# A change to a kernel

A Trainium2 kernel in raw Bass. Each change is traced through the code before it is run; then its result is given, and at the end why.

## The inputs

The reference program's inputs, by name, type and shape:

~~~text
x: float32 [4, 512, 512]
ctx_2048: float32 [4, 64, 512]
mask_BxS2_ik0: int32 [4, 64]
g_xattn: float32 [1]
g_ffn: float32 [1]
L0_xattn_Wq: float32 [512, 512]
L0_xattn_bq: float32 [512]
L0_xattn_Wk: float32 [512, 512]
L0_xattn_bk: float32 [512]
L0_xattn_Wv: float32 [512, 512]
L0_xattn_bv: float32 [512]
L0_xattn_Wo: float32 [512, 512]
L0_xattn_bo: float32 [512]
L0_xattn_ln_gamma: float32 [512]
L0_xattn_ln_beta: float32 [512]
L0_xattn_residual_scale: float32 []
L0_ffn_gate_weight: float32 [8, 512]
L0_ffn_gate_up_proj: float32 [8, 2048, 512]
L0_ffn_down_proj: float32 [8, 512, 1024]
~~~

## The kernel

This version passes the check below. Parts that the changes do not touch are left out, as marked.

~~~python
import concourse.bass as bass
from concourse import mybir
from contextlib import ExitStack
ALU = mybir.AluOpType
ACT = mybir.ActivationFunctionType
AX = mybir.AxisListType
F32 = mybir.dt.float32
F32R = mybir.dt.float32r
I32 = mybir.dt.int32
F16 = mybir.dt.float16
P = 128
H = 512
KC = H // P
NB = 4
S = 512
TT = S // P
NT = NB * TT
TOK = NB * S
T = 64
CT = (NB + 1) * T
NH, HD = 16, 32
PAIRS = NH // 2
E = 8
# ... lines 24 to 29 left out
MAXT = TOK * TOPK // P + E - 1
V_ORDER = (3, 0, 1, 2)
SLOTT = MAXT + 3
EPS = 1e-5
INV_SCALE = float(HD) ** -0.5
CLIP = 50.0 / INV_SCALE
NEG_BIG = -3.0e38
# ... lines 37 to 43 stand in the diff
            return scope.enter_context(nc.sbuf_tensor(name, shape, dt))
        def sem(name):
            return st.enter_context(nc.semaphore(name))
        bank = [st.enter_context(nc.psum_tensor(f"bank{i}", [P, 512], F32)) for i in range(8)]
        h_dram = nc.dram_tensor("h_rows", [TOK + P, HW], F32).ap()
        h_rows = h_dram.rearrange("(n p) d -> n p d", p=P)[:, :, 0:H]
        h_cw = h_dram.rearrange("(n p) d -> p n d", p=P)[:, 0:NT, H:HW]
        pad_cw = h_dram.rearrange("(n p) d -> n p d", p=P)[NT][:, H:HW]
        out_rows = out.rearrange("(n p) d -> n p d", p=P)
# ... lines 53 to 60 stand in the diff
        w_nxt = sb("w_nxt", [P, 1])
        tile_tab = sb("tile_tab", [P, SLOTT, 4], I32)
        n_tiles = sb("n_tiles", [P, 4], I32)
# ... lines 64 to 73 left out
        pa = ExitStack()
        o_un = sb("o_un", [P, KC, S], F32, pa)
        sc = sb("sc", [P, 2, S], F32, pa)
# ... lines 77 to 97 stand in the diff
        k_all = sb("k_all", [P, KC, NB * T], F32, pa)
        crs = ExitStack()
        c_raw = sb("c_raw", [P, KC, CT], F32, crs)
        crs.close()
        v_all = sb("v_all", [P, NB + 1, H], F32, pa)
        kbd_hi = sb("kbd_hi", [P, KC, P], F32R, pa)
# ... lines 104 to 108 left out
        bo_two = sb("bo_two", [P, H], F32R, pa)
        bsel = sb("bsel", [P, 2, KC, 4, HD], F32R, pa)
        ones_s = sb("ones_s", [LO_ROW + NH, KC, 4, HD], F32, pa)
        den = sb("den", [LO_ROW + NH, S // 2], F32, pa)
        rden = sb("rden", [LO_ROW + NH, S // 2], F32, pa)
        r_two = sb("r_two", [P, S // 2], F32R, pa)
# ... lines 115 to 123 stand in the diff
        rs_a = sb("rs_a", [P, TT], F32, pa)
        mn_a = sb("mn_a", [P, TT], F32, pa)
        nm_a = sb("nm_a", [P, TT], F32, pa)
# ... lines 127 to 187 left out
        def f32(ap):
            return ap.bitcast(F32)
        wload = [sem(f"attn_weights{w}_loaded") for w in range(4)]
        cload, xload, rload, crload, setup = (sem(n) for n in
            ("constants_loaded", "x_loaded", "residual_loaded", "context_loaded", "pool_setup"))
        gates_ready, w_hi_done, w_lo_done = sem("gates_ready"), sem("attn_w_hi"), sem("attn_w_lo")
        dset, row_load = sem("vector_setup"), sem("bias_rows_loaded")
# ... lines 195 to 199 left out
        c_h, c_l, kv_mm, kv_sb, k_h, k_l, v_h, v_l = (sem(n) for n in
            ("context_hi", "context_lo", "kv_product", "kv_biased", "k_hi_placed", "k_lo_placed",
             "v_hi_placed", "v_lo_placed"))
        q_mm, q_h, q_l = sem("q_product"), sem("q_hi_done"), sem("q_lo_done")
# ... lines 204 to 214 left out
        bo_done = sem("delta_bias_split")
        h_tr, h_ev, lg_mm, lg_done = (sem(n) for n in ("h_transposed", "h_evacuated", "logits_product", "logits_done"))
        x1_store = [sem(f"x1_tile{t}_stored") for t in range(TT)]
        h_store = [sem(f"h_tile{t}_stored") for t in range(TT)]
        pad_store = sem("pad_rows_stored")
# ... lines 220 to 232 left out
        def product3(eng, psum, a_hi, a_lo, b_hi, b_lo, n=KC, first=True, last=True):
            for k in range(n):
                for j, (a, b) in enumerate(((a_hi, b_hi), (a_hi, b_lo), (a_lo, b_hi))):
                    mm = eng.matmul(psum, a(k), b(k), start=(first and k == 0 and j == 0),
                                    stop=(last and k == n - 1 and j == 2))
            return mm
        k_bank = (bank[0], bank[1], bank[6], bank[7])
# ... lines 240 to 246 stand in the diff
            v = v_all[g * T:g * T + T, bass.ds(n + 1 - g, 1), :].rearrange("p o (m a d) -> p (o m) a d", m=KC, a=4)
            return v[:, :, 2 * q + g, :]
        def plain(eng):
# ... lines 250 to 258 stand in the diff
                    wk_load[k - 1] if k else wload[0], 16)
            sp.dma_start(raw[:, 1, :], w_attn[1]).then_inc(wload[1], 16)
            sp.dma_start(xs[:, :, :], x_b[0]).then_inc(xload, 16)
# ... lines 262 to 267 stand in the diff
                    sp.dma_start(out_rows[n * TT + t], xr[:, t, :]).then_inc(x1_store[t], 16)
                    sp.wait_ge(h_done, n * TT + t + 1)
                    sp.dma_start(h_rows[n * TT + t], dh[:, t, :]).then_inc(h_store[t], 16)
            def batch(b, back):
                sp.wait_ge(hs_done, b * TT + TT)
                sp.dma_start(xs[:, :, :], x_b[b + 1]).then_inc(xload, 16)
                if back:
# ... lines 275 to 280 stand in the diff
                batch(b, True)
            stores(LAST - 1)
            sp.wait_ge(o_l, NT)
            sp.wait_ge(o_l2, KC)
            sp.wait_ge(e_l, NB * PAIRS)
            for p in range(2):
                sp.dma_start(raw[:, p, :], w_exp[0, p]).then_inc(raw_in[p], 16)
            sp.wait_ge(d_mm, NT)
            for p in range(2, GU):
                sp.dma_start(raw[:, p, :], w_exp[0, p]).then_inc(raw_in[p], 16)
            stores(LAST)
            for t in range(TT):
                sp.wait_ge(x1_store[t], 16 * (NB + 1))
                sp.wait_ge(h_store[t], 16 * (NB + 1))
            sp.wait_ge(lg_done, TT + NT)
            for p in range(GU, GU + DH):
                sp.dma_start(raw[:, p, :], w_exp[0, p]).then_inc(raw_in[p], 16)
            sp.wait_ge(cw_ready, 1)
            sp.dma_start(h_cw, cw[:, :, :]).then_inc(cw_store, 16)
            sp.wait_ge(gath, 16)
            with sp.Fori(1, E) as e:
                for p in range(GU):
                    sp.wait_ge(gu_split, (e - 1) * GU + p + 1)
                    sp.dma_start(raw[:, p, :], w_exp[e, p]).then_inc(raw_in[p], 16)
                for p in range(DH):
                    sp.wait_ge(dn_split, (e - 1) * DH + p + 1)
                    sp.dma_start(raw[:, GU + p, :], w_exp[e, GU + p]).then_inc(raw_in[GU + p], 16)
        @block.vector
        def _(dve):
            dve.sem_inc(hd_l, 2)
            dve.sem_inc(lg_done, TT)
            dve.wait_ge(crload, 16)
            dve.wait_ge(c_h, 1)
            dve.tensor_tensor(c_lo[:, :, :], c_raw[:, :, :], f32(c_hi[:, :, :]), ALU.subtract).then_inc(c_l, 1)
            def split_weight(w):
                hi, lo = (a.rearrange("p k n -> p (k n)") for a in weight_halves[w])
                dve.wait_ge(w_hi_done, w)
                if w == 3:
                    dve.scalar_tensor_tensor(out=lo, in0=raw[:, w, :], scalar=tg[:, 2:3], in1=f32(hi),
                                             op0=ALU.mult, op1=ALU.subtract).then_inc(w_lo_done, 1)
                else:
                    dve.tensor_tensor(lo, raw[:, w, :], f32(hi), ALU.subtract).then_inc(w_lo_done, 1)
            def ln_statistics(n, tiles=range(TT)):
# ... lines 324 to 337 left out
                dve.tensor_scalar(ve_a[:, :], mv_a[:, :, 1], EPS, None, ALU.add).then_inc(ln_var, 1)
            def x_low(n, k):
                dve.wait_ge(xt_h, n * KC + k + 1)
                dve.tensor_tensor(xt_lo[:, k, :], bank[k % 2][:, :], f32(xt_hi[:, k, :]),
                                  ALU.subtract).then_inc(xt_l, 1)
            def q_low(n, m):
                dve.wait_ge(q_h, n * KC + m + 1)
                dve.scalar_tensor_tensor(out=q_lo[:, m, :], in0=bank[2 + m % 2][:, :], scalar=bcol[:, 0, m:m + 1],
                                         in1=f32(q_hi[:, m, :]), op0=ALU.add, op1=ALU.subtract).then_inc(q_l, 1)
            def k_low(n):
                for g in range(4):
# ... lines 349 to 351 left out
                    dve.tensor_tensor(kbd_lo[r, :, c], k_all[r, :, bass.ds(n * T, T)], f32(kbd_hi[r, :, c]),
                                      ALU.subtract).then_inc(k_l, 1)
            def v_low(n):
                for i in range(4):
                    q, g = i // 2, i % 2
                    r = slice(g * T, g * T + T)
                    dve.wait_ge(v_h, n * 4 + i + 1)
                    dve.tensor_tensor(vbd_lo[r, :, q, 2 * q + g, :], v_heads(n, q, g),
# ... lines 360 to 365 stand in the diff
                dve.wait_ge(r_h, n + 1)
                dve.tensor_tensor(r_two[2 * LO_ROW:3 * LO_ROW + NH, :], rden[:, :], f32(r_two[0:LO_ROW + NH, :]),
                                  ALU.subtract).then_inc(r_l, 1)
            def normalise(n, m):
                dve.wait_ge(r_mm, n * KC + m + 1)
                dve.wait_ge(o_ev, n * KC + m + 1)
                dve.tensor_tensor(o_un[:, m, :], bank[m % 2][:, :], o_un[:, m, :], ALU.mult).then_inc(o_nd, 1)
            def update_and_residual(n, u, r, last=False):
                delta = None if u is None else tail_bank[u] if last else bank[2 + u % 2]
                if r is not None:
                    dve.wait_ge(dgam, n * TT + r + 1)
                    dve.wait_ge(drstd, n * TT + r + 1)
                    if last:
                        dve.wait_ge(last_xb, r + 1)
                        dve.wait_ge(x1_store[r], 16 * NB)
                    else:
                        dve.wait_ge(xb_done, n * TT + r + 1)
                    dve.scalar_tensor_tensor(out=xr[:, r, :], in0=dh[:, r, :], scalar=rs[:, r:r + 1],
                                             in1=(xs if last else xr)[:, r, :],
                                             op0=ALU.mult, op1=ALU.add).then_inc(x1_done, 1)
# ... lines 386 to 394 left out
                if r is not None:
                    dve.wait_ge(hmean, n * TT + r + 1)
                    dve.tensor_scalar(veh[:, r:r + 1], mvh[:, r, 1:2], EPS, None, ALU.add).then_inc(hvar, 1)
                if u is not None:
# ... lines 399 to 402 left out
                    dve.tensor_scalar(ve[:, u:u + 1], mv[:, u, 1:2], EPS, None, ALU.add).then_inc(dvar, 1)
                    dve.wait_ge(h_store[u], (n + 1) * 16)
                    if last:
                        dve.wait_ge(h_tr, (n - 1) * TT + u + 1)
                    dve.scalar_tensor_tensor(out=dh[:, u, :], in0=delta[:, :], scalar=mv[:, u, 0:1],
                                             in1=rows[:, 2, :], op0=ALU.subtract, op1=ALU.mult).then_inc(dgam, 1)
# ... lines 409 to 412 left out
            def clip(b, s, first=False):
                dve.wait_ge(s_mm, b * PAIRS + s + 1)
                if not first:
# ... lines 416 to 433 stand in the diff
                if front and back:
                    x_low(b + 1, 0)
# ... lines 436 to 438 left out
                if front:
# ... lines 440 to 457 left out
                if front:
                    v_low(b + 1)
                    q_low(b + 1, 2)
                    q_low(b + 1, 3)
            for k in range(KC):
                dve.wait_ge(wk_h, k + 1)
                dve.tensor_tensor(wk_lo[:, k, :], raw[:, 0, k * H:(k + 1) * H], f32(wk_hi[:, k, :]),
# ... lines 465 to 471 stand in the diff
            for m in range(KC):
                kb = dve.tensor_scalar(k_all[:, m, :], k_bank[m][:, 0:NB * T], bcol[:, 1, m:m + 1], None, ALU.add)
# ... lines 474 to 484 stand in the diff
            x_low(0, 1)
# ... lines 486 to 495 stand in the diff
            dve.wait_ge(dset, 3)
# ... lines 497 to 515 stand in the diff
                    dve.wait_ge(r_mm, LAST * KC + m + 1)
                    dve.wait_ge(o_ev, NT)
                dve.tensor_tensor(o_un[:, m, cols], tail_bank[m][:, cols], o_un[:, m, cols], ALU.mult).then_inc(o_nd, 1)
            def first_half_low(m):
                dve.wait_ge(o_h, LAST * KC + m + 1)
                dve.tensor_tensor(o_lo[:, m, 0:S // 2], o_un[:, m, 0:S // 2], f32(o_hi[:, m, 0:S // 2]),
                                  ALU.subtract).then_inc(o_l, 1)
# ... lines 523 to 548 left out
            def split_lo(dst, hi, p, done):
                dve.tensor_tensor(dst.rearrange("p k n -> p (k n)"), raw[:, p, :],
                                  f32(hi.rearrange("p k n -> p (k n)")), ALU.subtract).then_inc(done, 1)
# ... lines 552 to 555 left out
            def link(ins):
                step[0] += 1
                ins.then_inc(rt, 1)
# ... lines 559 to 638 left out
            with dve.Fori(0, used) as g:
# ... lines 640 to 642 left out
                def hidden_lo(p):
                    dve.wait_ge(hd_h, g * GU + p + 1)
                    dve.tensor_tensor(hd_lo[:, 2 * p:2 * p + 2, :].rearrange("p k n -> p (k n)"),
                                      bank[4 + p % 2][:, 0:256],
                                      f32(hd_hi[:, 2 * p:2 * p + 2, :].rearrange("p k n -> p (k n)")),
                                      ALU.subtract).then_inc(hd_l, 1)
# ... lines 649 to 656 left out
                for p in range(GU):
                    dve.wait_ge(silu_done, g * GU + p + 1)
                    dve.tensor_tensor(hid[:, p, :], silu[:, p, :], bank[p][:, 256:512], ALU.mult).then_inc(hid_done, 1)
# ... lines 660 to 670 left out
                dve.tensor_tensor(gt_lo[:, :, :].rearrange("p k n -> p (k n)"), bank[6][:, :],
                                  f32(gt_hi[:, :, :].rearrange("p k n -> p (k n)")), ALU.subtract).then_inc(gt_l, 1)
# ... lines 673 to 676 left out
        def _(pool):
            pool.memset(ident[:, :], 0.0).then_inc(setup, 1)
            pool.wait_ge(setup, 1)
            pool.affine_select(out=ident[:, :], in_=ident[:, :], compare_op=ALU.not_equal, fill=1.0,
                               base=0, pattern=[[-1, P]], channel_multiplier=1).then_inc(setup, 1)
            pool.memset(mhalf[:, :], -0.5).then_inc(setup, 1)
            for tile in (kbd_hi, kbd_lo, vbd_hi, vbd_lo, hsel, two_rows, bo_two, bsel, r_two):
                pool.memset(f32(tile[:]), 0.0).then_inc(setup, 1)
            pool.memset(ones_s[:, :, :, :], 1.0).then_inc(setup, 1)
            pool.memset(den[:, :], 1.0).then_inc(setup, 1)
            pool.wait_ge(setup, 14)
            for g in range(2):
                pool.memset(f32(hsel[g * T:g * T + T, NH - 2 + g:NH - 1 + g]), 1.0).then_inc(setup, 1)
            for i, row in enumerate((0, LO_ROW, 2 * LO_ROW, 3 * LO_ROW)):
                pool.wait_ge(setup, 16 + i)
                pool.affine_select(out=bsel[row:row + NH, i % 2, :, :, :], in_=ones_s[0:NH, :, :, :],
                                   compare_op=ALU.is_equal,
                                   fill=0.0, base=0, pattern=[[-4, KC], [-1, 4], [0, HD]],
                                   channel_multiplier=1).then_inc(setup, 1)
# ... lines 696 to 704 stand in the diff
                pool.wait_ge(ln_rstd, n + 1)
                pool.tensor_tensor(nm_a[:, :], mn_a[:, :], rs_a[:, :], ALU.mult).then_inc(ln_bias, 1)
            def o_low(n, m):
                pool.wait_ge(o_h, n * KC + m + 1)
                pool.tensor_tensor(o_lo[:, m, :], o_un[:, m, :], f32(o_hi[:, m, :]), ALU.subtract).then_inc(o_l, 1)
            def add_beta(n, t):
                pool.wait_ge(rload, (n + 1) * 16)
                pool.tensor_tensor(xr[:, t, :], xr[:, t, :], rows[:, 3, :], ALU.add).then_inc(xb_done, 1)
# ... lines 713 to 715 left out
            def inverse_h(n, t):
# ... lines 717 to 720 left out
                pool.tensor_scalar(nmh[:, t:t + 1], mvh[:, t, 0:1], rsh[:, t:t + 1], -1.0,
                                   ALU.mult, ALU.mult).then_inc(hbias, 1)
            def ex_low(b, s):
                pool.wait_ge(e_h, b * PAIRS + s + 1)
                pool.tensor_tensor(ex_lo[:, s % RING, :], ex[:, s % 2, :], f32(ex_hi[:, s % RING, :]),
                                   ALU.subtract).then_inc(e_l, 1)
# ... lines 727 to 757 left out
            pool.wait_ge(setup, 22)
# ... lines 759 to 768 left out
            pattern(pidx[:, :], [[0, 1]], TOK + 1, 1)
# ... lines 770 to 772 left out
            pool.wait_ge(rt_pool, 10)
            pool.affine_select(out=upper[:, :], in_=upper[:, :], compare_op=ALU.is_gt, fill=0.0,
# ... lines 775 to 780 stand in the diff
            batch(0, False, True)
            with pool.Fori(1, LAST) as b:
                batch(b, True, True)
            def last_x_beta(t):
                pool.wait_ge(hs_done, NT)
                pool.tensor_tensor(xs[:, t, :], xs[:, t, :], rows[:, 3, :], ALU.add).then_inc(last_xb, 1)
# ... lines 787 to 800 left out
            for m in range(KC):
                pool.wait_ge(o_h, NT + m + 1)
                pool.tensor_tensor(o_lo[:, m, S // 2:S], o_un[:, m, S // 2:S], f32(o_hi[:, m, S // 2:S]),
                                   ALU.subtract).then_inc(o_l2, 1)
# ... lines 805 to 819 left out
            pool.tensor_tensor(w_oh[:, :, :, :], oh[:, :, :, :], wk[:, :, :].unsqueeze(3).to_broadcast(NE4),
                               ALU.mult).then_inc(rt_pool, 1)
            pool.wait_ge(rt_pool, 13)
            pool.tensor_tensor(cw[:, :, :], w_oh[:, 0, :, :], w_oh[:, 1, :, :], ALU.add).then_inc(cw_ready, 1)
            pool.wait_ge(rt, tile_step[0])
            for t in range(NT):
                pool.tensor_scalar(tok_tile[:, 1, t, :], iota_tile[:, :], tile_f[:, 1, t:t + 1], tok1[:, t:t + 1],
                                   ALU.is_equal, ALU.mult).then_inc(entry_tok, 1)
            pool.wait_ge(slots, 1)
# ... lines 829 to 835 stand in the diff
                                        ).then_inc(gath, 16)
            gather(slot_idx[:, 0:1])
# ... lines 838 to 843 left out
            pool.sem_inc(idx_s, 1)
            pool.wait_ge(tables, 1)
            used = pool.value_load(n_tiles[0:1, 0:1], min_val=1, max_val=MAXT)
            with pool.Fori(0, used) as g:
# ... lines 848 to 860 left out
                pool.indirect_dma_start(out=out[:, :],
                                        out_offset=bass.IndirectOffsetOnAxis(ap=s_idx[:, 0:1], axis=0),
                                        in_=y_sb[:, :], in_offset=None,
                                        compute_op=ALU.add).then_inc(scat, 16)
                pool.wait_ge(scat, g * 16 + 16)
                pool.sem_inc(y_free, 1)
            pool.wait_ge(gath, used * 16 + 32)
            for t in range(TT):
                pool.wait_ge(x1_store[t], 16 * (NB + 1))
# ... lines 870 to 879 stand in the diff
                act.wait_ge(wload[w], 16)
                hi = weight_halves[w][0].rearrange("p k n -> p (k n)")
                if w == 3:
                    act.wait_ge(dset, 1)
# ... lines 884 to 895 left out
            def q_high(n, m):
                act.wait_ge(q_mm, n * KC + m + 1)
                act.activation(q_hi[:, m, :], bank[2 + m % 2][:, :], ACT.Identity,
                               bias=bcol[:, 0, m:m + 1]).then_inc(q_h, 1)
# ... lines 900 to 947 left out
            def batch(b, back, front):
# ... lines 949 to 1012 left out
                if front:
                    q_high(b + 1, 2)
# ... lines 1015 to 1017 left out
                if front:
                    q_high(b + 1, 3)
                if back:
                    keep_logits(b - 1, 3)
# ... lines 1022 to 1043 stand in the diff
                batch(b, True, True)
            def o_high_half(half):
                cols = slice(half * (S // 2), (half + 1) * (S // 2))
                act.wait_ge(d_mm, (LAST - 1 + half) * TT + 2 * (1 - half))
                for m in range(KC):
                    act.wait_ge(o_nd, (LAST + half) * KC + m + 1)
                    act.activation(o_hi[:, m, cols], o_un[:, m, cols], ACT.Copy).then_inc(o_h, 1)
# ... lines 1051 to 1100 left out
            with act.Fori(0, used) as g:
# ... lines 1102 to 1132 left out
                act.activation(w_nxt[:, :], xg[:, bass.ds(expert + last + H, 1)], ACT.Copy).then_inc(w_next, 1)
# ... lines 1134 to 1143 left out
        def _(pe):
            pe.sem_inc(y_ready, 1)
            pe.wait_ge(setup, 2)
            def stay_busy(n, psum):
                for _ in range(n):
                    pe.transpose(psum[:, 0:P], ident[:, :], ident[:, :])
            def x_transposes(n, chunks=range(KC)):
                pe.wait_ge(hs_done, n * TT + TT)
                for k in chunks:
                    if k >= 2:
                        pe.wait_ge(xt_l, n * KC + k - 1)
                    for t in range(TT):
                        tr = pe.transpose(bank[k % 2][:, t * P:(t + 1) * P], hs[:, t, k * P:(k + 1) * P], ident[:, :])
                    tr.then_inc(xt_tr, 1)
            def q_product(n, m):
# ... lines 1159 to 1165 stand in the diff
                if m == 0:
                    pe.wait_ge(k_l, b * 4 + 4)
                else:
                    pe.wait_ge(s_clip, b * PAIRS + 2 * m)
                for j, (k_, q_) in enumerate(((kbd_hi, q_hi), (kbd_hi, q_lo), (kbd_lo, q_hi))):
                    for half in range(2):
                        r = slice(half * 64, half * 64 + 64)
                        mm = pe.matmul(bank[4 + half][:, :], k_[r, m, :], q_[r, m, :], start=(j == 0), stop=(j == 2))
                        if j == 2:
                            mm.then_inc(s_mm, 1)
            def pv(b, s, back):
                m, j = s // 2, s % 2
                pe.wait_ge(e_l, b * PAIRS + s + 1)
                if s == 0:
                    pe.wait_ge(v_l, b * 4 + 4)
                if j == 0 and (m >= 1 or back):
                    pe.wait_ge(o_ev, b * KC + m)
                if s == 0 and back:
                    pe.wait_ge(den_c, b)
                product3(pe, bank[6][:, :],
                         lambda k: vbd_hi[:, m, j, :, :].rearrange("p a d -> p (a d)"),
                         lambda k: vbd_lo[:, m, j, :, :].rearrange("p a d -> p (a d)"),
                         lambda k: ex_hi[:, s % RING, :], lambda k: ex_lo[:, s % RING, :], n=1, first=(j == 0), last=(j == 1))
                at = NH - 2 - 2 * s
                for a, e_ in enumerate((ex_hi, ex_lo)):
                    mm = pe.matmul(bank[7][:, :], hsel[:, at:at + P], e_[:, s % RING, :],
                                   start=(s == 0 and a == 0), stop=(s == PAIRS - 1 and a == 1))
                mm.then_inc(pair_mm, 1)
            def spread(n, m):
# ... lines 1195 to 1199 left out
                for half in range(2):
                    cols = slice(half * (S // 2), (half + 1) * (S // 2))
                    mm = pe.matmul(bank[m % 2][:, cols], bsel[:, half, m, :, :].rearrange("p a d -> p (a d)"), r_two[:, :],
                                   start=True, stop=True)
                mm.then_inc(r_mm, 1)
            def o_product(n, t):
                if t >= 2:
                    pe.wait_ge(dgam, n * TT + t - 1)
                for k in range(KC):
                    if t == 0:
# ... lines 1210 to 1216 stand in the diff
                pe.wait_ge(r_l, NB)
                pe.wait_ge(s_clip, NB * PAIRS)
                pe.wait_ge(o_ev, NT)
                for m in range(KC):
                    for half in range(2):
                        cols = slice(half * (S // 2), (half + 1) * (S // 2))
                        mm = pe.matmul(tail_bank[m][:, cols], bsel[:, half, m, :, :].rearrange("p a d -> p (a d)"), r_two[:, :],
                                       start=True, stop=True)
                    mm.then_inc(r_mm, 1)
            def last_o_product(t):
# ... lines 1227 to 1229 left out
                for k in range(KC):
                    if t == 0:
# ... lines 1232 to 1238 stand in the diff
                pe.wait_ge(h_done, n * TT + t + 1)
                if t >= 2 and not tail:
# ... lines 1241 to 1244 left out
            def router(n, t, tail=False):
                pe.wait_ge(h_ev, n * TT + t + 1)
                for k in range(KC):
# ... lines 1248 to 1294 stand in the diff
                        pe.wait_ge(xt_l, b * KC + KC + 3)
                    h_transposes(b - 1, 0)
                pv(b, 6, back)
                if front:
                    if back:
                        pe.wait_ge(dgam, b * TT - 1)
                    q_product(b + 1, 0)
# ... lines 1302 to 1315 left out
                if front:
                    pe.wait_ge(q_l, b * KC + KC + 1)
                    q_product(b + 1, 2)
# ... lines 1319 to 1321 left out
                if front:
                    pe.wait_ge(q_l, b * KC + KC + 2)
# ... lines 1324 to 1330 stand in the diff
                for m in range(KC):
                    mm = product3(pe, k_bank[m][:, 0:NB * T], lambda _: wk_hi[:, k, m * P:(m + 1) * P],
                                  lambda _: wk_lo[:, k, m * P:(m + 1) * P], lambda _: c_hi[:, k, 0:NB * T],
                                  lambda _: c_lo[:, k, 0:NB * T], n=1, first=(k == 0), last=(k == KC - 1))
# ... lines 1335 to 1355 stand in the diff
                batch(b, True, True)
            spread(LAST - 1, 0)
            spread(LAST - 1, 1)
            pv(LAST, 0, True)
            spread(LAST - 1, 2)
            spread(LAST - 1, 3)
            pv(LAST, 1, True)
# ... lines 1363 to 1460 left out
def kernel(x, ctx_2048, mask_BxS2_ik0, g_xattn, g_ffn, L0_xattn_Wq, L0_xattn_bq, L0_xattn_Wk, L0_xattn_bk,
# ... lines 1462 to 1466 left out
    def c(a):
        return np.ascontiguousarray(np.asarray(a))
    def by_rows(w):
        return np.asarray(w).T.reshape(-1, P, w.shape[0]).transpose(1, 0, 2)
    mask = np.tile(np.asarray(mask_BxS2_ik0).T, (2, 1))
    ctx_t = np.asarray(ctx_2048)[[0, 1, 2, 3, 0]].transpose(2, 0, 1).reshape(KC, P, CT).transpose(1, 0, 2)
    w_attn = np.stack([by_rows(w).reshape(P, KC * H) for w in (L0_xattn_Wk, L0_xattn_Wv, L0_xattn_Wq, L0_xattn_Wo)])
    b_cols = np.stack([np.asarray(b).reshape(KC, P).T for b in (L0_xattn_bq, L0_xattn_bk)], axis=1)
# ... lines 1475 to 1485 stand in the diff
        arrays[f"in_{name}"] = c(a)
        aps[name] = nc.dram_tensor(f"in_{name}", a.shape, mybir.dt.from_np(a.dtype), kind="ExternalInput").ap()
    out = nc.dram_tensor("out_rows", [TOK + P, H], F32, kind="ExternalOutput").ap()
    flamingo_gated_block(nc, out=out, **aps)
    r = run_bass_kernel_spmd(nc, [arrays], core_ids=[0])
    return r.results[0]["out_rows"][:TOK].reshape(NB, S, H)
~~~

## The check

Each version is built for the chip and then run in the instruction-level simulator with its race detector on. The run must end, and the outputs must be finite and agree with the reference within bounds. A version can fail by a data race, a semaphore race, a deadlock, NaN or inf, wrong values, a read of memory that it has not written, or a refusal by the build. The simulator fills memory that was never written with NaN and refuses most reads of bytes that still belong to an earlier tile.

## Change 1, to the kernel above

~~~diff
--- before.py
+++ after.py
@@ -37,7 +37,7 @@
 HW = H + E
 LO_ROW = 32
 RING = 4
-def flamingo_gated_block(nc, x, ctx_t, mask, w_attn, b_cols, b_rows, gates, gate_t, w_exp, out):
+def flamingo_gated_block(nc, x, ctx_t, consts, w_attn, b_rows, w_exp, out):
     st = ExitStack()
     with st:
         def sb(name, shape, dt=F32, scope=st):
@@ -53,8 +53,11 @@
         x_b = x.rearrange("(b t p) d -> b p t d", p=P, t=TT)
         ident = sb("ident", [P, P])
         logits = sb("logits", [P, NT, E])
-        gate_w = sb("gate_w", [P, KC, E])
-        gsc = sb("gsc", [P, 3])
+        cst = sb("cst", [P, NB + 2 * KC + 3 + KC * E])
+        mask_sb = cst[:, 0:NB].bitcast(I32)
+        bcol = cst[:, NB:NB + 2 * KC].rearrange("p (a k) -> p a k", a=2)
+        gsc = cst[:, NB + 2 * KC:NB + 2 * KC + 3]
+        gate_w = cst[:, NB + 2 * KC + 3:NB + 2 * KC + 3 + KC * E].rearrange("p (k e) -> p k e", k=KC)
         tg = sb("tg", [P, 3])
         slot_idx = sb("slot_idx", [P, SLOTT], I32)
         w_cur = sb("w_cur", [P, 1])
@@ -77,21 +80,23 @@
         ex = sb("ex", [P, 2, S], F32, pa)
         o_hi = sb("o_hi", [P, KC, S], F32R, pa)
         o_lo = sb("o_lo", [P, KC, S], F32R, pa)
+        vws = ExitStack()
+        wv_hi, wv_lo = (sb(n, [P, KC, H], F32R, vws) for n in ("wv_hi", "wv_lo"))
+        vws.close()
         dh = sb("dh", [P, TT, H], F32, pa)
         xr = sb("xr", [P, TT, H], F32, pa)
-        w_hi = sb("w_hi", [P, 2, KC, H], F32R, pa)
-        w_lo = sb("w_lo", [P, 2, KC, H], F32R, pa)
+        wq_hi, wq_lo = (sb(n, [P, KC, H], F32R, pa) for n in ("wq_hi", "wq_lo"))
+        cts = ExitStack()
+        c_hi, c_lo = (sb(n, [P, KC, CT], F32R, cts) for n in ("c_hi", "c_lo"))
+        cts.close()
+        wo_hi, wo_lo = (sb(n, [P, KC, H], F32R, pa) for n in ("wo_hi", "wo_lo"))
         kvw = ExitStack()
-        wk_hi, wk_lo, wv_hi, wv_lo = (sb(n, [P, KC, H], F32R, kvw) for n in ("wk_hi", "wk_lo", "wv_hi", "wv_lo"))
+        wk_hi, wk_lo = (sb(n, [P, KC, H], F32R, kvw) for n in ("wk_hi", "wk_lo"))
         kvw.close()
         xt_hi = sb("xt_hi", [P, KC, S], F32R, pa)
         xt_lo = sb("xt_lo", [P, KC, S], F32R, pa)
         q_hi = sb("q_hi", [P, KC, S], F32R, pa)
         q_lo = sb("q_lo", [P, KC, S], F32R, pa)
-        cts = ExitStack()
-        c_hi = sb("c_hi", [P, KC, CT], F32R, cts)
-        c_lo = sb("c_lo", [P, KC, CT], F32R, cts)
-        cts.close()
         ex_hi = sb("ex_hi", [P, RING, S], F32R, pa)
         ex_lo = sb("ex_lo", [P, RING, S], F32R, pa)
         ht = sb("ht", [P, 2, KC, P], F32, pa)
@@ -115,9 +120,7 @@
         xs = sb("xs", [P, TT, H], F32, pa)
         hs = sb("hs", [P, TT, H], F32, pa)
         rows = sb("rows", [P, 4, H], F32, pa)
-        bcol = sb("bcol", [P, 2, KC], F32, pa)
         lim = sb("lim", [P, NB], F32, pa)
-        mask_sb = sb("mask_sb", [P, NB], I32, pa)
         st_a = sb("st_a", [P, TT, 6], F32, pa)
         mv_a = sb("mv_a", [P, TT, 2], F32, pa)
         ve_a = sb("ve_a", [P, TT], F32, pa)
@@ -240,7 +243,7 @@
         LAST = NB - 1
         tail_bank = (bank[4], bank[5], bank[6], bank[7])
         weight_halves = ((wk_hi[:, :, :], wk_lo[:, :, :]), (wv_hi[:, :, :], wv_lo[:, :, :]),
-                         (w_hi[:, 0, :, :], w_lo[:, 0, :, :]), (w_hi[:, 1, :, :], w_lo[:, 1, :, :]))
+                         (wq_hi[:, :, :], wq_lo[:, :, :]), (wo_hi[:, :, :], wo_lo[:, :, :]))
         def h_bank(t, tail):
             return bank[t if tail else t % 2]
         def v_heads(n, q, g):
@@ -250,9 +253,6 @@
             eng.wait_ge(wload[0], 16)
         @block.sync
         def _(sp):
-            for t in range(TT):
-                sp.sem_inc(x1_store[t], 16)
-                sp.sem_inc(h_store[t], 16)
             sp.dma_start(c_raw[:, :, :], ctx_t).then_inc(crload, 16)
             for k in range(KC):
                 sp.dma_start(raw[:, 0, k * H:(k + 1) * H], w_attn[0][:, k * H:(k + 1) * H]).then_inc(
@@ -262,6 +262,9 @@
             sp.dma_start(raw[:, 2, :], w_attn[2]).then_inc(wload[2], 16)
             sp.dma_start(rows[:, :, :], b_rows.partition_broadcast(P)).then_inc(row_load, 16)
             sp.dma_start(raw[:, 3, :], w_attn[3]).then_inc(wload[3], 16)
+            for t in range(TT):
+                sp.sem_inc(x1_store[t], 16)
+                sp.sem_inc(h_store[t], 16)
             def stores(n):
                 for t in range(TT):
                     sp.wait_ge(x1_done, n * TT + t + 1)
@@ -275,6 +278,8 @@
                     stores(b - 1)
                 for t in range(TT):
                     sp.wait_ge(x1_store[t], (b + 1) * 16)
+                if not back:
+                    sp.wait_ge(kv_mm, 1 + NB)
                 sp.dma_start(xr[:, :, :], x_b[b]).then_inc(rload, 16)
             batch(0, False)
             with sp.Fori(1, LAST) as b:
@@ -360,6 +365,7 @@
                                       f32(vbd_hi[r, :, q, 2 * q + g, :]), ALU.subtract).then_inc(v_l, 1)
             def invert_sums(n):
                 dve.wait_ge(den_c, n + 1)
+                dve.wait_ge(pad_store, 80)
                 dve.reciprocal(rden[:, :], den[:, :]).then_inc(den_r, 1)
                 dve.wait_ge(den_r, n + 1)
                 dve.tensor_scalar(r_two[0:LO_ROW + NH, :], rden[:, :], 1.0, None, ALU.mult).then_inc(r_h, 1)
@@ -416,18 +422,38 @@
                     dve.wait_ge(s_exp, b * PAIRS + s - 1)
                 dve.tensor_scalar(sc[:, s % 2, :], bank[4 + s % 2][:, :], lim[:, bass.ds(b, 1)], -CLIP,
                                   ALU.min, ALU.max).then_inc(s_clip, 1)
+            def split_bias():
+                dve.wait_ge(dset, 5)
+                dve.wait_ge(setup, 22)
+                dve.tensor_scalar(bo_two[0:1, :], rows[0:1, 1, :], 1.0, None, ALU.mult).then_inc(bo_done, 1)
+                dve.tensor_scalar(bo_two[LO_ROW:LO_ROW + 1, :], rows[LO_ROW:LO_ROW + 1, 1, :], 1.0, None,
+                                  ALU.mult).then_inc(bo_done, 1)
+                dve.wait_ge(bo_done, 2)
+                dve.tensor_tensor(bo_two[LO_ROW:LO_ROW + 1, :], rows[LO_ROW:LO_ROW + 1, 1, :],
+                                  f32(bo_two[LO_ROW:LO_ROW + 1, :]), ALU.subtract).then_inc(bo_done, 1)
+            v_bank = {3: bank[5], 0: bank[2], 1: bank[0], 2: bank[1]}
+            def v_bias(i, places):
+                dve.wait_ge(kv_mm, i + 2)
+                for place in places:
+                    dve.tensor_tensor(v_all[:, place, :], v_bank[V_ORDER[i]][:, :], rows[:, 0, :],
+                                      ALU.add).then_inc(kv_sb, 1)
             def batch(b, back, front):
                 if back:
                     for m in range(KC):
                         normalise(b - 1, m)
                 clip(b, 2)
                 clip(b, 3)
+                if not back:
+                    v_bias(2, (2,))
                 if front:
                     ln_statistics(b + 1)
                 if back:
                     update_and_residual(b - 1, 0, None)
                 clip(b, 4)
                 clip(b, 5)
+                if not back:
+                    v_bias(3, (3,))
+                    split_bias()
                 if back:
                     update_and_residual(b - 1, 1, 0)
                     update_and_residual(b - 1, 2, 1)
@@ -465,7 +491,7 @@
                                   ALU.subtract).then_inc(wk_l, 1)
             split_weight(1)
             ln_statistics(0)
-            dve.wait_ge(cload, 64)
+            dve.wait_ge(cload, 16)
             dve.tensor_scalar(tg[:, 2:3], gsc[:, 2:3], 0.0, 0.3, ALU.max, ALU.min).then_inc(dset, 1)
             dve.tensor_scalar(lim[:, :], mask_sb[:, :], 0.5, 2.0 * CLIP, ALU.is_gt, ALU.mult).then_inc(dset, 1)
             dve.wait_ge(kv_mm, 1)
@@ -474,11 +500,6 @@
                 if m % 2 == 1:
                     kb.then_inc(kv_sb, 1)
             split_weight(2)
-            def v_bias(i, places):
-                dve.wait_ge(kv_mm, i + 2)
-                for place in places:
-                    dve.tensor_tensor(v_all[:, place, :], bank[2 + (place - 1) % NB][:, :], rows[:, 0, :],
-                                      ALU.add).then_inc(kv_sb, 1)
             dve.wait_ge(row_load, 16)
             v_bias(0, (NB, 0))
             x_low(0, 0)
@@ -486,10 +507,8 @@
             v_bias(1, (1,))
             x_low(0, 2)
             x_low(0, 3)
-            v_bias(2, (2,))
             k_low(0)
             v_low(0)
-            v_bias(3, (3,))
             q_low(0, 0)
             dve.wait_ge(dset, 2)
             dve.tensor_scalar(lim[:, :], lim[:, :], -CLIP, None, ALU.add).then_inc(dset, 1)
@@ -497,19 +516,11 @@
             q_low(0, 1)
             clip(0, 0, True)
             clip(0, 1, True)
+            q_low(0, 2)
             dve.wait_ge(gates_ready, 1)
             dve.tensor_scalar(rows[:, 1, :], rows[:, 1, :], tg[:, 2:3], None, ALU.mult).then_inc(dset, 1)
             dve.tensor_scalar(rows[:, 2:4, :], rows[:, 2:4, :], tg[:, 0:1], None, ALU.mult).then_inc(dset, 1)
-            q_low(0, 2)
             q_low(0, 3)
-            dve.wait_ge(dset, 5)
-            dve.wait_ge(setup, 22)
-            dve.tensor_scalar(bo_two[0:1, :], rows[0:1, 1, :], 1.0, None, ALU.mult).then_inc(bo_done, 1)
-            dve.tensor_scalar(bo_two[LO_ROW:LO_ROW + 1, :], rows[LO_ROW:LO_ROW + 1, 1, :], 1.0, None,
-                              ALU.mult).then_inc(bo_done, 1)
-            dve.wait_ge(bo_done, 2)
-            dve.tensor_tensor(bo_two[LO_ROW:LO_ROW + 1, :], rows[LO_ROW:LO_ROW + 1, 1, :],
-                              f32(bo_two[LO_ROW:LO_ROW + 1, :]), ALU.subtract).then_inc(bo_done, 1)
             def normalise_half(half, m):
                 cols = slice(half * (S // 2), (half + 1) * (S // 2))
                 if half == 0:
@@ -696,9 +707,6 @@
             for i, row in enumerate((0, LO_ROW)):
                 pool.wait_ge(setup, 20 + i)
                 pool.memset(f32(two_rows[row:row + 1, :]), 1.0).then_inc(setup, 1)
-            pool.dma_start(out_rows[NT], f32(kbd_hi[:, :, :]).rearrange("p k n -> p (k n)")).then_inc(pad_store, 16)
-            pool.dma_start(h_rows[NT], f32(kbd_hi[:, :, :]).rearrange("p k n -> p (k n)")).then_inc(pad_store, 16)
-            pool.dma_start(pad_cw, f32(kbd_hi[:, 0, 0:E])).then_inc(pad_store, 16)
             def ln_inverse(n):
                 pool.wait_ge(ln_var, n + 1)
                 pool.tensor_tensor(rs_a[:, :], ve_a[:, :], mhalf[:, :], ALU.pow).then_inc(ln_rstd, 1)
@@ -775,6 +783,11 @@
                                base=0, pattern=[[1, P]], channel_multiplier=-1).then_inc(rt_pool, 1)
             pool.affine_select(out=tri[:, :, :], in_=tri[:, :, :], compare_op=ALU.is_ge, fill=0.0,
                                base=0, pattern=[[1, E], [-1, E]], channel_multiplier=0).then_inc(rt_pool, 1)
+            for half in range(2):
+                cols = slice(half * (S // 2), (half + 1) * (S // 2))
+                pool.dma_start(out_rows[NT][:, cols], f32(r_two[:, :])).then_inc(pad_store, 16)
+                pool.dma_start(h_rows[NT][:, cols], f32(r_two[:, :])).then_inc(pad_store, 16)
+            pool.dma_start(pad_cw, f32(r_two[:, 0:E])).then_inc(pad_store, 16)
             pool.wait_ge(dset, 5)
             ex_low(0, 0)
             ex_low(0, 1)
@@ -829,7 +842,7 @@
             for t in range(TT):
                 pool.wait_ge(h_store[t], 16 * (NB + 1))
             pool.wait_ge(cw_store, 16)
-            pool.wait_ge(pad_store, 48)
+            pool.wait_ge(pad_store, 80)
             def gather(rows):
                 pool.indirect_dma_start(out=xg[:, 0:HW], out_offset=None, in_=h_dram[:, :],
                                         in_offset=bass.IndirectOffsetOnAxis(ap=rows, axis=0)
@@ -870,10 +883,6 @@
         @block.scalar
         def _(act):
             act.sem_inc(y_free, 1)
-            act.dma_start(mask_sb[:, :], mask).then_inc(cload, 16)
-            act.dma_start(bcol[:, :, :], b_cols).then_inc(cload, 16)
-            act.dma_start(gsc[:, :], gates.partition_broadcast(P)).then_inc(cload, 16)
-            act.dma_start(gate_w[:, :, :], gate_t).then_inc(cload, 16)
             act.wait_ge(crload, 16)
             act.activation(c_hi[:, :, :], c_raw[:, :, :], ACT.Copy).then_inc(c_h, 1)
             def split_weight(w):
@@ -1022,22 +1031,22 @@
             for k in range(KC):
                 act.wait_ge(wk_load[k - 1] if k else wload[0], 16)
                 act.activation(wk_hi[:, k, :], raw[:, 0, k * H:(k + 1) * H], ACT.Copy).then_inc(wk_h, 1)
+            act.dma_start(cst[:, :], consts).then_inc(cload, 16)
             split_weight(1)
             split_weight(2)
-            act.wait_ge(cload, 64)
+            act.wait_ge(cload, 16)
             act.activation(tg[:, 0:2], gsc[:, 0:2], ACT.Tanh).then_inc(gates_ready, 1)
             normalise_x(0)
             x_high(0)
             act.wait_ge(setup, 22)
-            act.wait_ge(pad_store, 48)
             act.wait_ge(kv_sb, 5)
             k_high(0)
             v_high(0)
             q_high(0, 0)
             q_high(0, 1)
             exp_and_high(0, 0, True)
+            q_high(0, 2)
             exp_and_high(0, 1, True)
-            q_high(0, 2)
             q_high(0, 3)
             batch(0, False, True)
             with act.Fori(1, LAST) as b:
@@ -1159,7 +1168,7 @@
                 if m == 0:
                     pe.wait_ge(xt_l, n * KC + KC)
                 product3(pe, bank[2 + m % 2][:, :],
-                         lambda k: w_hi[:, 0, k, m * P:(m + 1) * P], lambda k: w_lo[:, 0, k, m * P:(m + 1) * P],
+                         lambda k: wq_hi[:, k, m * P:(m + 1) * P], lambda k: wq_lo[:, k, m * P:(m + 1) * P],
                          lambda k: xt_hi[:, k, :], lambda k: xt_lo[:, k, :]).then_inc(q_mm, 1)
             def scores(b, m):
                 pe.wait_ge(q_l, b * KC + m + 1)
@@ -1210,7 +1219,7 @@
                         pe.wait_ge(o_l, n * KC + k + 1)
                     mm = product3(pe, bank[2 + t % 2][:, :],
                                   lambda _: o_hi[:, k, t * P:(t + 1) * P], lambda _: o_lo[:, k, t * P:(t + 1) * P],
-                                  lambda _: w_hi[:, 1, k, :], lambda _: w_lo[:, 1, k, :],
+                                  lambda _: wo_hi[:, k, :], lambda _: wo_lo[:, k, :],
                                   n=1, first=(k == 0), last=False)
                 pe.matmul(bank[2 + t % 2][:, :], two_rows[:, :], bo_two[:, :], start=False, stop=True).then_inc(d_mm, 1)
             def last_spread():
@@ -1232,7 +1241,7 @@
                         pe.wait_ge(o_l, LAST * KC + k + 1)
                     mm = product3(pe, tail_bank[t][:, :],
                                   lambda _: o_hi[:, k, t * P:(t + 1) * P], lambda _: o_lo[:, k, t * P:(t + 1) * P],
-                                  lambda _: w_hi[:, 1, k, :], lambda _: w_lo[:, 1, k, :],
+                                  lambda _: wo_hi[:, k, :], lambda _: wo_lo[:, k, :],
                                   n=1, first=(k == 0), last=False)
                 pe.matmul(tail_bank[t][:, :], two_rows[:, :], bo_two[:, :], start=False, stop=True).then_inc(d_mm, 1)
             def h_transposes(n, t, tail=False):
@@ -1248,47 +1257,50 @@
                     mm = pe.matmul(h_bank(t, tail)[:, 0:E], ht[:, t % 2, k, :], gate_w[:, k, :],
                                    start=(k == 0), stop=(k == KC - 1))
                 mm.then_inc(lg_mm, 1)
-            def first_part(b):
-                scores(b, 0)
-                pe.wait_ge(q_l, b * KC + 1)
-                q_product(b, 2)
-                pe.wait_ge(q_l, b * KC + 2)
-                q_product(b, 3)
+            def v_product(n, psum):
+                two = slice(n * T, n * T + 2 * T)
+                product3(pe, psum[:, :], lambda k: c_hi[:, k, two], lambda k: c_lo[:, k, two],
+                         lambda k: wv_hi[:, k, :], lambda k: wv_lo[:, k, :]).then_inc(kv_mm, 1)
+            def first_half(b):
+                pv(b, 0, False)
+                scores(b, 2)
+                v_product(1, bank[0])
+                pv(b, 1, False)
+                pv(b, 2, False)
+                scores(b, 3)
+                v_product(2, bank[1])
+                pv(b, 3, False)
+                pv(b, 4, False)
+                pe.wait_ge(kv_sb, 2 + NB + 1)
+                x_transposes(b + 1, range(0, 2))
+                pv(b, 5, False)
+                x_transposes(b + 1, range(2, KC))
             def batch(b, back, front):
                 if back:
                     spread(b - 1, 0)
                     spread(b - 1, 1)
-                else:
-                    scores(b, 1)
-                pv(b, 0, back)
-                if back:
+                    pv(b, 0, back)
                     spread(b - 1, 2)
                     spread(b - 1, 3)
-                pv(b, 1, back)
-                if back:
+                    pv(b, 1, back)
                     scores(b, 1)
                     pe.wait_ge(q_l, b * KC + 3)
                     o_product(b - 1, 0)
-                else:
-                    scores(b, 2)
-                pv(b, 2, back)
-                if back:
+                    pv(b, 2, back)
                     scores(b, 2)
                     pe.wait_ge(q_l, b * KC + 4)
                     o_product(b - 1, 1)
-                pv(b, 3, back)
-                if back:
+                    pv(b, 3, back)
                     o_product(b - 1, 2)
+                    pv(b, 4, back)
+                    if front:
+                        x_transposes(b + 1, range(0, 2))
+                    scores(b, 3)
+                    pv(b, 5, back)
+                    if front:
+                        x_transposes(b + 1, range(2, KC))
                 else:
-                    scores(b, 3)
-                pv(b, 4, back)
-                if front:
-                    x_transposes(b + 1, range(0, 2))
-                if back:
-                    scores(b, 3)
-                pv(b, 5, back)
-                if front:
-                    x_transposes(b + 1, range(2, KC))
+                    first_half(b)
                 if back:
                     o_product(b - 1, 3)
                     if front:
@@ -1324,7 +1336,7 @@
                     q_product(b + 1, 3)
                 if back:
                     router(b - 1, 3)
-            stay_busy(36, bank[3])
+            stay_busy(30, bank[3])
             pe.wait_ge(c_l, 1)
             for k in range(KC):
                 pe.wait_ge(wk_l, k + 1)
@@ -1335,21 +1347,20 @@
             mm.then_inc(kv_mm, 1)
             pe.wait_ge(setup, 22)
             pe.wait_ge(w_lo_done, 1)
-            for i, n in enumerate(V_ORDER):
-                two = slice(n * T, n * T + 2 * T)
-                product3(pe, bank[2 + n][:, :], lambda k: c_hi[:, k, two], lambda k: c_lo[:, k, two],
-                         lambda k: wv_hi[:, k, :], lambda k: wv_lo[:, k, :]).then_inc(kv_mm, 1)
-                if i >= 2:
-                    if i == 2:
-                        pe.wait_ge(kv_sb, 1)
-                    x_transposes(0, range(2 * i - 4, 2 * i - 2))
+            v_product(3, bank[5])
+            v_product(0, bank[2])
+            pe.wait_ge(kv_sb, 1)
+            x_transposes(0)
             pe.wait_ge(w_lo_done, 2)
             pe.wait_ge(kv_sb, 5)
             q_product(0, 0)
-            pe.wait_ge(kv_sb, 6)
             q_product(0, 1)
-            pe.wait_ge(kv_sb, 2 + NB + 1)
-            first_part(0)
+            scores(0, 0)
+            pe.wait_ge(q_l, 1)
+            q_product(0, 2)
+            scores(0, 1)
+            pe.wait_ge(q_l, 2)
+            q_product(0, 3)
             batch(0, False, True)
             pe.wait_ge(bo_done, 3)
             with pe.Fori(1, LAST) as b:
@@ -1475,11 +1486,12 @@
     b_rows = np.stack([np.asarray(b) for b in (L0_xattn_bv, L0_xattn_bo, L0_xattn_ln_gamma, L0_xattn_ln_beta)])
     gates = np.concatenate([np.asarray(g).reshape(1) for g in (g_xattn, g_ffn, L0_xattn_residual_scale)])
     gate_t = by_rows(L0_ffn_gate_weight)
+    consts = np.concatenate([c(mask).view(np.float32), b_cols.reshape(P, 2 * KC), np.tile(gates, (P, 1)),
+                             gate_t.reshape(P, KC * E)], axis=1)
     gu = np.asarray(L0_ffn_gate_up_proj).reshape(E, 2, GU, 256, KC, P).transpose(0, 2, 5, 4, 1, 3)
     dn = np.asarray(L0_ffn_down_proj).reshape(E, H, DH, 4, P).transpose(0, 2, 4, 3, 1)
     w_exp = np.concatenate([gu.reshape(E, GU, P, PW), dn.reshape(E, DH, P, PW)], axis=1)
-    ins = dict(x=np.asarray(x).reshape(TOK, H), ctx_t=ctx_t, mask=mask, w_attn=w_attn, b_cols=b_cols,
-               b_rows=b_rows, gates=gates, gate_t=gate_t, w_exp=w_exp)
+    ins = dict(x=np.asarray(x).reshape(TOK, H), ctx_t=ctx_t, consts=consts, w_attn=w_attn, b_rows=b_rows, w_exp=w_exp)
     nc = bacc.Bacc("TRN2", target_bir_lowering=False, num_devices=1)
     arrays, aps = {}, {}
     for name, a in ins.items():
~~~

### Trace

1. Hunks, in order.
 - Signature: `mask, b_cols, gates, gate_t` become `consts`.
 - `cst` [P,47] replaces four tiles; `mask_sb`, `bcol`, `gsc`, `gate_w` become views of it.
 - Scopes: `wv_*` under `dh`/`xr`, `c_*` under `wo_*`, `wk_*` under `xt_*`; `w_hi/w_lo` become `wq_*`, `wo_*`.
 - SP: the `x1_store`/`h_store` pre-increments move later; new `kv_mm` wait before the first `xr` load.
 - DVE: `invert_sums` waits `pad_store` 80; `split_bias` and two `v_bias` calls move into batch 0; `cload` 16; `q_low(0, 2)` moves up.
 - Pool: pad rows come from `r_two` in five DMAs; the gather waits for 80.
 - ACT: one constants DMA; the pad wait goes; `q_high(0, 2)` moves up.
 - PE: `v_product`, `first_half`, banks 5, 2, 0, 1; new start order; 30 warm-up transposes.
 - Host: `consts` is concatenated.

2. Constants. Width is 4 + 8 + 3 + 32 = 47, and the host concatenates mask, b_cols, gates, gate_t in that order. `c(mask).view(np.float32)` keeps bits if the mask has 4-byte elements; the old mask DMA filled an I32 tile from the ACT queue, and the Trainium skill's DMA page allows casting only from GpSimd, so it has. `.bitcast(I32)` restores the integers. The `(a k)` view matches `b_cols.reshape(P, 2 * KC)`, and `(k e)` matches `gate_t`. All offsets are multiples of four bytes. One DMA gives `cload` 16, and both printed waits ask for 16. ACT and DVE pass that wait before `bcol` or `gsc` is read; PE reads `gate_w` only after outputs derived from those engines.

3. Overlays in bytes per partition. `wv_hi`, `wv_lo` are 8192 each, so they cover `dh` and `xr` exactly. `c_hi`, `c_lo` are 4·320·4 = 5120 each: `wo_hi` covers all of `c_hi` and 3072 bytes of `c_lo`, and `wo_lo` starts on the last 2048 of `c_lo`. `wk_*` covers `xt_*`. The scoped overlays add no peak: wq plus wo is the old 32 KiB.

4. Is `xr` loaded while `wv_lo` is still read? SP has `if not back: sp.wait_ge(kv_mm, 1 + NB)`, which is 5. Increments are 1 for K, then 2 for v3, 3 for v0, 4 for v1, 5 for v2. Five means the last V product has finished, so this closes. `dh` is first written by `update_and_residual(0, 0, None)` in batch 1, from a delta that PE produces long after v2.

5. Is `xt_hi` written over `wk_hi` too early? `x_transposes(0)` follows the K product on PE. The TensorE page of the Trainium skill says matmuls complete in program order, so `xt_tr` implies the K reads are done; `xt_lo` follows through `xt_h`. Closed.

6. Is `wo_*` written while `c_*` is still read by v1 and v2? For DVE, `v_bias(3, (3,))` waits `kv_mm` 5 in batch 0 after `clip(b, 5)`. The call `split_weight(3)` is not among DVE's printed lines before that, so it can only lie in the left-out part of the batch that follows, after 5. For ACT, the printed waits of `split_weight(3)` are `wload[3]` and `dset` 1, neither ordering it after v2. Its call is not in the printed start sequence, so it must be in left-out lines of ACT's `batch`. A call after an evacuation of the second pair group or after `x_high(1, ...)` is safe: `pv(b, 3, False)` and the transposes are issued after `v_product(2, bank[1])`. A call among the first exponentials would race. The deciding line is left out, so this remains a risk and not a finding.

7. V placement. `v_bank` gives 3→5, 0→2, 1→0, 2→1, matching `v_product(3, bank[5])`, `(0, bank[2])`, `(1, bank[0])`, `(2, bank[1])`. Places are (4,0), 1, 2, 3 as before. `kv_sb` counts 2 for K, 4 after v3, 5 after v0, 6, 7. Batch 0 needs places 1 and 0, hence 5 is enough for ACT's `v_high(0)`. For batch 1 place 2 is needed by ACT: `vbd_hi` is one buffer that every `pv` of batch 0 reads, so replacing it safely means being behind `pv(0, 7)`, which PE issues after `wait_ge(kv_sb, 2 + NB + 1)` = 7. The wait itself is left out.

8. Banks. Bank 5 is read by `v_bias(0)` and bank 2 by `v_bias(1)`; PE waits `kv_sb` 5 before `q_product(0, 0)` and thus before `scores(0, 0)`. Bank 3 now has only warm-up before `q_product(0, 1)`, so losing the wait for 6 does no harm. Banks 0 and 1 hold x chunks until `xt_l` 4, which `q_product(0, 0)` awaits, so v1 and v2 may write them; their readers give `kv_sb` 6 and 7, and the transposes for batch 1 wait for 7. Closed.

9. Start order. After q0 and q1, `scores(0, 0)` needs `q_l` 1 and `k_l` 4. `q_product(0, 2)` reuses bank 2 after `q_l` 1. `scores(0, 1)` needs `q_l` 2 and `s_clip` 2; DVE gives them by `q_low(0, 1)`, `clip(0, 0)`, `clip(0, 1)`. Then `q_product(0, 3)` runs. DVE's `q_low(0, 2)` needs ACT's third `q_high`, which needs only `q_mm` 3 and the exponential of pair 0. No cycle.

10. Does `v_bias` in batch 0 block a clip that PE needs? `v_bias(2)` needs `kv_mm` 4, after `pv(0)` and `scores(0, 2)`; the latter needs `s_clip` 4, given by clips 2 and 3 just before. `v_bias(3)` needs 5, after `scores(0, 3)`, needing `s_clip` 6 from clips 4 and 5, again just before. `pv(1)` and `pv(2)` need `e_l` 2 and 3 and `o_ev` 1, from ACT and Pool on pairs already clipped. SP issues the `xs` load for `ln_statistics(1)` before its own `kv_mm` wait. The residual of batch 0 is needed by `update_and_residual(0, ...)` in batch 1; Pool's `add_beta` call is left out, and would only cycle if placed before `ex_low(0, 2)`.

11. Pad rows. `r_two` is zeroed by Pool before `setup` 14, and Pool waits 22 before the DMAs. Two halves of 256 columns cover 512; `r_two[:, 0:E]` covers the weights. 2·2·16 + 16 = 80. DVE first writes `r_two` after `pad_store` 80, and only the full total is awaited, so shared increments do not mislead. `kbd_hi` is no longer a DMA source, and `setup` 22 remains before `k_high`, so removing ACT's pad wait closes.

12. `split_bias`. It waits `dset` 5, which DVE itself reached before `q_low(0, 3)`, and keeps its internal `bo_done` wait. PE waits `bo_done` 3 before batch 1's products. Nothing on PE in batch 0 reads `bo_two`.

13. SP pre-increments. They still precede SP's own waits and any store's increment on those semaphores. Early waiters merely wait a little longer. No order is lost.

14. Weighing. Every printed count and bank closes. The riskiest new access is ACT's write of `wo_hi` over `c_hi` and part of `c_lo`. No printed line closes it outright; it is ordered if the left-out call follows anything PE does after `v_product(2, bank[1])`, and DVE's half is ordered by `v_bias(3)`'s wait on `kv_mm` 5. No failure follows from the printed lines, so the forecast is a pass, with a data race at that write as the chief alternative.

Verdict before the run: it passes the check (chance of passing: 68 in 100).

### Result

The version passed the check.

## Why change 1 passed

A near version read memory that it had not written, or went out of bounds:

~~~text
RuntimeError: Attempt to read data for sbuf tensor c_hi (id: 42) accessed memory that's potentially conflicting with
  - ex_hi (line 44, 
~~~

From that version to this one (the hunks that bear on the fault; 4 others are left out):

~~~diff
--- before.py
+++ after.py
@@ -81,10 +81,16 @@
         o_hi = sb("o_hi", [P, KC, S], F32R, pa)
         o_lo = sb("o_lo", [P, KC, S], F32R, pa)
+        vws = ExitStack()
+        wv_hi, wv_lo = (sb(n, [P, KC, H], F32R, vws) for n in ("wv_hi", "wv_lo"))
+        vws.close()
         dh = sb("dh", [P, TT, H], F32, pa)
         xr = sb("xr", [P, TT, H], F32, pa)
-        w_hi = sb("w_hi", [P, 2, KC, H], F32R, pa)
-        w_lo = sb("w_lo", [P, 2, KC, H], F32R, pa)
+        wq_hi, wq_lo = (sb(n, [P, KC, H], F32R, pa) for n in ("wq_hi", "wq_lo"))
+        cts = ExitStack()
+        c_hi, c_lo = (sb(n, [P, KC, CT], F32R, cts) for n in ("c_hi", "c_lo"))
+        cts.close()
+        wo_hi, wo_lo = (sb(n, [P, KC, H], F32R, pa) for n in ("wo_hi", "wo_lo"))
         kvw = ExitStack()
-        wk_hi, wk_lo, wv_hi, wv_lo = (sb(n, [P, KC, H], F32R, kvw) for n in ("wk_hi", "wk_lo", "wv_hi", "wv_lo"))
+        wk_hi, wk_lo = (sb(n, [P, KC, H], F32R, kvw) for n in ("wk_hi", "wk_lo"))
         kvw.close()
         xt_hi = sb("xt_hi", [P, KC, S], F32R, pa)
@@ -92,8 +98,4 @@
         q_hi = sb("q_hi", [P, KC, S], F32R, pa)
         q_lo = sb("q_lo", [P, KC, S], F32R, pa)
-        cts = ExitStack()
-        c_hi = sb("c_hi", [P, KC, CT], F32R, cts)
-        c_lo = sb("c_lo", [P, KC, CT], F32R, cts)
-        cts.close()
         ex_hi = sb("ex_hi", [P, RING, S], F32R, pa)
         ex_lo = sb("ex_lo", [P, RING, S], F32R, pa)
@@ -277,4 +279,6 @@
                 for t in range(TT):
                     sp.wait_ge(x1_store[t], (b + 1) * 16)
+                if not back:
+                    sp.wait_ge(kv_mm, 1 + NB)
                 sp.dma_start(xr[:, :, :], x_b[b]).then_inc(rload, 16)
             batch(0, False)
~~~

The change moves the V products for batches 1 and 2 into batch 0. So `c_hi`, `c_lo` and `wv_*` are read after `pv(b, 0, False)`, when exponentials have already been written. Each overlay must therefore hold tiles first written after those products.

In the near version the `cts` scope closed just before `ex_hi` and `ex_lo`, so `c_hi` began on the bytes of `ex_hi`. The first `ex_hi` data must exist before `pv(b, 0, False)`, and `v_product(1, bank[0])` comes after it on PE. The message names that pair: data of `c_hi` read in conflict with `ex_hi`.

Here `cts` closes before `wo_hi, wo_lo`, which take the last weight split. `wv_*` likewise leaves the `xt`/`q` region, whose tiles are written before v1 and v2, for `dh` and `xr`. The line `sp.wait_ge(kv_mm, 1 + NB)` holds the `xr` load until `kv_mm` is 5, the count after the last V product. Only `wk_*`, finished before the first x transpose, stays over `xt_*`. What orders the `wo_*` writes stands in lines left out; the pass shows that the checker found no conflict there.

On a chip. No chip run of this version is shown, and a pass in the simulator leaves that open.

The trace in hindsight. The forecast was right. Steps 3, 4 and 6 decided it: the new overlays, the `xr` wait, and `wo_*` over `c_*`. Step 3's bytes recount correctly: 4·320·4 = 5120, twice 10240, so `wo_hi` takes 8192 and `wo_lo` starts on the last 2048. Step 4's count recounts to 1 + 4 = 5. Step 10 says "`pv(1)` and `pv(2)` need `e_l` 2 and 3 and `o_ev` 1": `pv(1)` has j = 1 and waits only for `e_l` 2; `o_ev` 1 belongs to `pv(2)`. Step 6 says that DVE's `split_weight(3)` "can only lie in the left-out part of the batch that follows"; that goes beyond the print, since lines 523 to 548, also left out, must hold DVE's call of batch 0 and could hold the split ahead of it. Step 6 rested on the left-out call of `split_weight(3)`, step 7 on the left-out wait ahead of `v_high`, step 10 on the left-out `add_beta` call; the pass settles these for the checker.

To carry over. When reads of scoped tiles are moved later in a raw kernel, list which tiles share their bytes and check that each one's first write is ordered after the last moved read, by program order plus a semaphore such as the `kv_mm` wait before the `xr` load.
